# Softmax denominators taken from the Exp activation's accumulator instead of a ones column in V, with normalisation folded into the partial-output scaling on the Vector engine

A Trainium2 kernel in raw Bass, reviewed for correctness before it was run.

## The reference

~~~python
import numpy as np
import jax
import jax.numpy as jnp
def _softmax(x, axis=-1):
    return jax.nn.softmax(x, axis=axis)
def _gelu(x):
    return jax.nn.gelu(x, approximate=True)
def _silu(x):
    return jax.nn.silu(x)
def _sigmoid(x):
    return jax.nn.sigmoid(x)
def _layernorm(x, axis=-1, eps=1e-05):
    m = jnp.mean(x, axis=axis, keepdims=True)
    v = jnp.var(x, axis=axis, keepdims=True)
    return (x - m) / jnp.sqrt(v + eps)
def _scatter_add(tgt, idx, src, axis=0):
    return tgt.at[idx].add(src)
def _segment_sum(src, seg, n):
    return jax.ops.segment_sum(src, seg, n)
kernel_name = 'mk_sandwich_d1_jaxref_r2_2c6d74'
def setup_inputs(seed: int=0):
    np.random.seed(seed)
    _w = jnp.asarray
    def _L0_attn_setup():
        import jax, jax.numpy as jnp
        import numpy as np
        NUM_HEADS = 16
        key = jax.random.key(seed)
        ks = jax.random.split(key, 9)
        B, S, D = (2, 1024, 1024)
        scale = 1.0 / np.sqrt(D).astype(np.float32)
        x = jax.random.normal(ks[0], (B, S, D), jnp.float32)
        wq = jax.random.normal(ks[1], (D, D), jnp.float32) * scale
        wk = jax.random.normal(ks[2], (D, D), jnp.float32) * scale
        wv = jax.random.normal(ks[3], (D, D), jnp.float32) * scale
        wo = jax.random.normal(ks[4], (D, D), jnp.float32) * scale
        bq = jax.random.normal(ks[5], (D,), jnp.float32) * 0.02
        bk = jax.random.normal(ks[6], (D,), jnp.float32) * 0.02
        bv = jax.random.normal(ks[7], (D,), jnp.float32) * 0.02
        bo = jax.random.normal(ks[8], (D,), jnp.float32) * 0.02
        return {'x': x, 'wq': wq, 'bq': bq, 'wk': wk, 'bk': bk, 'wv': wv, 'bv': bv, 'wo': wo, 'bo': bo}
    _L0_attn_in = _L0_attn_setup()
    def _L0_ffn_setup():
        import jax, jax.numpy as jnp
        import numpy as np
        B, T, D = (4, 512, 1024)
        N, S, H = (8, 8, 8)
        ETA = 1.0
        key = jax.random.key(seed)
        ks = jax.random.split(key, 9)
        return {'x': jax.random.normal(ks[0], (B, T, D), jnp.float32), 'select_weight': jax.random.normal(ks[1], (N, D, S), jnp.float32) / D, 'select_mean_diff': jax.random.normal(ks[2], (N, D), jnp.float32) / D, 'imp_center': jax.random.normal(ks[3], (N,), jnp.float32), 'imp_slope': jax.random.normal(ks[4], (N,), jnp.float32) * 5.0, 'lora_update': jax.random.normal(ks[5], (N, D, H), jnp.float32) * 0.02, 'lora_degen': jax.random.normal(ks[6], (N, D, H), jnp.float32) * 0.02, 'bias_w': jax.random.normal(ks[7], (N, D), jnp.float32) * 0.02, 'debias_w': jax.random.normal(ks[8], (N, D), jnp.float32) * 0.02}
    _L0_ffn_in = _L0_ffn_setup()
    _d = {'L0_attn_x': _L0_attn_in['x'], 'L0_attn_wq': _L0_attn_in['wq'], 'L0_attn_bq': _L0_attn_in['bq'], 'L0_attn_wk': _L0_attn_in['wk'], 'L0_attn_bk': _L0_attn_in['bk'], 'L0_attn_wv': _L0_attn_in['wv'], 'L0_attn_bv': _L0_attn_in['bv'], 'L0_attn_wo': _L0_attn_in['wo'], 'L0_attn_bo': _L0_attn_in['bo'], 'L0_ffn_select_weight': _L0_ffn_in['select_weight'], 'L0_ffn_select_mean_diff': _L0_ffn_in['select_mean_diff'], 'L0_ffn_imp_center': _L0_ffn_in['imp_center'], 'L0_ffn_imp_slope': _L0_ffn_in['imp_slope'], 'L0_ffn_lora_update': _L0_ffn_in['lora_update'], 'L0_ffn_lora_degen': _L0_ffn_in['lora_degen'], 'L0_ffn_bias_w': _L0_ffn_in['bias_w'], 'L0_ffn_debias_w': _L0_ffn_in['debias_w']}
    _x0 = _d['L0_attn_x']
    _d['L0_attn_x'] = jax.random.normal(jax.random.fold_in(jax.random.key(seed), 1), (2, 2048, 1024), dtype=_x0.dtype)
    del _x0
    return _d
def reference(L0_attn_x, L0_attn_wq, L0_attn_bq, L0_attn_wk, L0_attn_bk, L0_attn_wv, L0_attn_bv, L0_attn_wo, L0_attn_bo, L0_ffn_select_weight, L0_ffn_select_mean_diff, L0_ffn_imp_center, L0_ffn_imp_slope, L0_ffn_lora_update, L0_ffn_lora_degen, L0_ffn_bias_w, L0_ffn_debias_w):
    def _L0_attn_ref(x, wq, bq, wk, bk, wv, bv, wo, bo):
        import jax, jax.numpy as jnp
        import numpy as np
        NUM_HEADS = 16
        B, S, D = x.shape
        H = NUM_HEADS
        hd = D // H
        inv_sqrt_hd = jnp.float32(1.0 / np.sqrt(hd))
        q = (x @ wq.T + bq).reshape(B, S, H, hd)
        k = (x @ wk.T + bk).reshape(B, S, H, hd)
        v = (x @ wv.T + bv).reshape(B, S, H, hd)
        scores = jnp.einsum('bqhd,bkhd->bhqk', q, k) * inv_sqrt_hd
        causal = jnp.triu(jnp.ones((S, S), dtype=bool), k=1)
        scores = jnp.where(causal[None, None, :, :], -jnp.inf, scores)
        probs = jax.nn.softmax(scores, axis=-1)
        attn = jnp.einsum('bhqk,bkhd->bqhd', probs, v).reshape(B, S, D)
        return attn @ wo.T + bo
    def _L0_ffn_ref(x, select_weight, select_mean_diff, imp_center, imp_slope, lora_update, lora_degen, bias_w, debias_w):
        import jax, jax.numpy as jnp
        import numpy as np
        B, T, D = (4, 512, 1024)
        N, S, H = (8, 8, 8)
        ETA = 1.0
        x_diff = x[:, None, :, :] - select_mean_diff[None, :, None, :]
        x_diff = x_diff / jnp.linalg.norm(x_diff, axis=3, keepdims=True)
        cont = jnp.einsum('nds,bntd->bnts', select_weight, x_diff) ** 2
        score = cont.sum(axis=-1)
        gate = jax.nn.sigmoid(imp_slope[None, :, None] * (score - imp_center[None, :, None]))
        sel_scale = gate.max(axis=1)[..., None]
        sel_idx = gate.argmax(axis=1)
        debias = jnp.take(debias_w, sel_idx, axis=0)
        bias = jnp.take(bias_w, sel_idx, axis=0)
        upd = jnp.take(lora_update, sel_idx, axis=0)
        dgn = jnp.take(lora_degen, sel_idx, axis=0)
        x_debias = x - debias
        mod_x = jnp.einsum('btdh,btd->bth', upd, x_debias)
        degen_up = jnp.einsum('btdh,bth->btd', dgn, mod_x)
        mod_x_bias = ETA * (bias + degen_up)
        return (1.0 - sel_scale) * x + sel_scale * mod_x_bias
    x = L0_attn_x
    x = x + _layernorm(_L0_attn_ref(_layernorm(x, axis=-1), L0_attn_wq, L0_attn_bq, L0_attn_wk, L0_attn_bk, L0_attn_wv, L0_attn_bv, L0_attn_wo, L0_attn_bo), axis=-1)
    x = x + _layernorm(_L0_ffn_ref(_layernorm(x, axis=-1), L0_ffn_select_weight, L0_ffn_select_mean_diff, L0_ffn_imp_center, L0_ffn_imp_slope, L0_ffn_lora_update, L0_ffn_lora_degen, L0_ffn_bias_w, L0_ffn_debias_w), axis=-1)
    return x
_drawn_inputs = setup_inputs
def setup_inputs(seed=0):
    import zlib
    import numpy as np
    out = dict(_drawn_inputs(seed))
    spreads = {}
    factors = {'L0_attn_bq': 4.513, 'L0_attn_bk': 8.0, 'L0_ffn_debias_w': 5.239}
    for name, (base, spread) in spreads.items():
        noise = np.random.default_rng([zlib.crc32(name.encode()), seed]).standard_normal(out[name].shape)
        drawn = base * np.exp(spread * noise) if base else spread * noise
        out[name] = jnp.asarray(drawn.astype(out[name].dtype))
    for name, factor in factors.items():
        out[name] = (out[name] * factor).astype(out[name].dtype)
    return out
~~~

## The kernel before

This version passed the check below.

Parts that the change does not touch are left out, as marked.

~~~python
import math
from collections import namedtuple
from contextlib import ExitStack
import concourse.bass as bass
from concourse import mybir
ALU = mybir.AluOpType
ACT = mybir.ActivationFunctionType
F32 = mybir.dt.float32
F16 = mybir.dt.float16
AX_X = mybir.AxisListType.X
P = 128
B, S, D, H = 2, 2048, 1024, 16
HD = D // H
BH = B * H
KT = D // P
EPS = 1e-5
QT = S // P
N_EXP, N_SEL, N_LOW = 8, 8, 8
FF = N_EXP * N_SEL + N_EXP * N_LOW + N_EXP
LOWS = N_EXP * N_LOW
BIAS_HI, BIAS_LO = LOWS, LOWS + 32
X_SCALE, W_SCALE, QKV_SCALE, P_SCALE = 2.0 ** 4, 2.0 ** 8, 2.0 ** 3, 2.0 ** 8
LOG_P_SCALE = math.log(P_SCALE)
PROJ_UNSCALE = QKV_SCALE / (X_SCALE * W_SCALE)
SOFTMAX_SCALE = HD ** -0.5 / QKV_SCALE ** 2
OUT_UNSCALE = 1.0 / (QKV_SCALE * W_SCALE)
FFN_SCALE = 2.0 ** 12
DOTS_UNSCALE = 1.0 / (X_SCALE * FFN_SCALE)
PAIRS = BH // 2
HALF_PAIRS = PAIRS // B
HEADS = (slice(0, HD), slice(HD, P))
W_COLS = KT * P + P
CHUNK = 8
ROUNDS = [(14, 0), (13, 1), (12, 2), (15, 7), (11, 3), (10, 4), (9, 5), (8, 6)]
FIRST_ROUNDS = [(8, 6), (9, 5), (10, 4), (11, 3), (12, 2), (13, 1), (14, 0), (15, 7)]
N_ROUND = len(ROUNDS)
SHORT_SLOTS = [3, 4, 5, 6, 0, 1, 2, 7]
# ... lines 38 to 48 left out
STEPS, FIRST_STEPS = steps(ROUNDS), steps(FIRST_ROUNDS)
# ... lines 50 to 52 left out
NSTEP = len(STEPS)
N_PART = 3 * N_ROUND
parts_before = lambda p, i: N_PART * p + sum(len(step.parts) for step in steps_of(p)[:i])
is_diagonal = lambda part: part[1] + part[2] == part[0] + 1
NTASK = 2 * NSTEP
LAG = 3
S_RING = 3
P_BLOCKS, HL_BLOCKS, PT_BLOCKS, T_RING = 24, 40, 40, 16
TASK_BLOCKS = [step.blocks for p in range(PAIRS) for step in steps_of(p) for h in range(2)]
# ... lines 62 to 70 left out
TURNED_STEPS = (7, 9, 11, 13, 15)
TURNED = [NTASK * (PAIRS - 1) + 2 * j + 1 for j in TURNED_STEPS]
split_before = lambda n: sum(m not in TURNED for m in range(n))
dmas_upto = lambda n: sum(m not in TURNED for m in range(n % T_RING, n + 1, T_RING))
P_AT, P_BEFORE = ring(P_BLOCKS)
HL_AT, HL_BEFORE = ring(HL_BLOCKS)
PT_AT, PT_BEFORE = ring(PT_BLOCKS)
N_UNIT = 12
UNITS = {"start": [(m, c) for c in range(4) for m in "vkq"],
# ... lines 80 to 88 left out
LATE_UNIT = 8
WO_SLOTS = [(p, i) for p in range(HALF_PAIRS, PAIRS - 2) for i in (1, 5, 7, 8, 10, 12, 14, 16)][1:]
WO_GAP = 4
# ... lines 92 to 98 left out
WO_STEPS = wo_places()
WO_LOAD_STEP = 5
KIND = {0: "first", PAIRS - 1: "last", PAIRS - 2: "prelast", HALF_PAIRS - 2: "pre", HALF_PAIRS - 1: "turn"}
order_of = lambda p: UNITS["start" if p == 0 else KIND.get(p - 1, "mid")]
WHICH = {"q": 0, "k": 1, "v": 2}
ATOMS = {"q": KT, "k": KT, "v": 4 * KT}
UNIT_STEPS = {"first": [1, 1, 2, 2, 1, 1, 1, 2, 1, 2, 1, 2], "mid": [1, 1, 1, 2, 1, 2, 1, 2, 1, 2, 1, 2],
              "pre": [1, 1, 1, 2, 1, 1, 1, 2, 2, 1, 2, 2], "turn": [1, 1, 1, 2, 1, 1, 1, 2, 2, 1, 2, 2],
              "prelast": [2] * LATE_UNIT, "last": [1, 1, 1, 2]}
UNIT_AT = {kind: [(u + (LATE_UNIT if kind == "last" else 0), i, n) for u, n in enumerate(counts) for i in range(n)]
           for kind, counts in UNIT_STEPS.items()}
units_of = lambda p: min(p + 1, PAIRS - 1)
SPLITS = {"mid": {2: "q", 5: "k", 14: "v"}, "pre": {2: "q", 13: "k", 16: "v"}, "turn": {2: "q", 13: "k", 16: "v"}}
# ... lines 112 to 115 left out
LN_TILES = S // P
NORM_STEPS = {tile: [divmod(7 * tile + i, NSTEP) for i in (2, 4, 6)] for tile in range(LN_TILES)}
def norm_tiles(p, i, part):
    return [tile for tile, at in NORM_STEPS.items() if at[part] == (p, i)]
TURN_CHUNKS = [0, 1, 3, 2]
TURN_TILES = [4 * c + i for c in TURN_CHUNKS for i in range(4)]
TURN_STEPS = {"pre": {i: n for n, i in enumerate((6, 7, 9, 10, 11, 13, 14, 16))},
              "turn": {i: 8 + n for n, i in enumerate((0, 1, 3, 4, 5, 7, 8, 9))}}
PE_TILES = 8
START_AT = {4: [0], 6: [1], 8: [2], 9: [3], 11: [4], 13: [5], 15: [6]}
FIRST_LATE = 7
FIRST_SPLITS = {0: "v", 1: "k", 2: "q"}
LAST_CHUNK = N_UNIT - 3
X_RING = 8
def units_ending(kind, i):
    return [u for u, part, n in UNIT_AT[kind][i:i + 1] if part == n - 1] if i >= 0 else []
def attend_phase(nc, x, w_pairs, mask_in, xn_scratch, wo_scratch, o_scratch, arena, fin):
    with ExitStack() as ctx:
        sb = lambda name, shape, dt: ctx.enter_context(nc.sbuf_tensor(name, shape, dt))
        sem = lambda name: ctx.enter_context(nc.semaphore(name))
# ... lines 136 to 141 left out
        nat = [sb(f"nat{i}", [P, 4, S], F16) for i in range(2)]
        v = [sb(f"v{i}", [P, QT, 2, 2, HD + 2], F16) for i in range(2)]
        probs = sb("probs", [P, P_BLOCKS * P], F32)
        hl = sb("hl", [P, 2 * HL_BLOCKS * P], F16)
        pt = sb("pt", [P, 2 * PT_BLOCKS, P], F16)
        neg_max = sb("neg_max", [P, N_ROUND, 3, 2], F32)
        exp_bias = sb("exp_bias", [P, N_ROUND, 3, 2], F32)
        bias_min = sb("bias_min", [P, 2], F32)
        factor = sb("factor", [P, 2, 2], F32)
        o_part = sb("o_part", [P, 2, 2, HD + 1], F32)
        o_long = sb("o_long", [P, 2, HD + 1], F32)
        inv_long = sb("inv_long", [P, 2], F32)
        inv_short = sb("inv_short", [P, 2], F32)
        o_rows = sb("o_rows", [P, 2, 4, 2, HD], F32)
        o_hl = sb("o_hl", [P, 2, 4, 2, 2 * HD], F16)
        mask = sb("mask", [P, P], F32)
        x_in, xn = fin["x_raw"], fin["x_pair"]
        wo_mean = sb("wo_mean", [P, KT], F32)
        row_mean = sb("row_mean", [P, 3], F32)
        stats = sb("stats_a", [P, 2, 6], F32)
        moments = sb("moments_a", [P, 2], F32)
        var_eps = sb("var_eps_a", [P, 1], F32)
        rstd = sb("rstd_a", [P, 2], F32)
        odd_mean = sb("odd_mean", [P, 1], F32)
        odd_square = sb("odd_square", [P, 1], F32)
        eps = sb("eps_a", [P, 1], F32)
        minus_half = sb("minus_half_a", [P, 1], F32)
        s_ps, o_ps, u_ps = fin["s_ps"], fin["o_ps"], fin["u_ps"]
        o_acc = o_ps[:, 0:6 * (HD + 1)].rearrange("p (a h f) -> p a h f", a=3, h=2)
        consts_loaded = sem("consts_loaded_a")
        set_done = sem("set_done_a")
        pool_set = sem("pool_set")
        zeros_set = sem("zeros_set")
        xn_stored = sem("xn_stored")
        x_loaded = [sem(f"x_loaded{i}") for i in range(X_RING + 1)]
        stats_done = sem("stats_done_a")
        moments_done = sem("moments_done_a")
        odd_mean_done = sem("odd_mean_done")
        odd_square_done = sem("odd_square_done")
        first_ps_done = sem("first_ps_done")
        var_done = sem("var_done_a")
        rstd_done = sem("rstd_done_a")
# ... lines 184 to 202 left out
        pt_done = [sem(f"pt_done{i}") for i in range(T_RING)]
        pv_done = sem("pv_done")
        turned_done = sem("turned_done")
        turned_hi_done = sem("turned_hi_done")
        turned_lo_done = sem("turned_lo_done")
        min_done = sem("min_done")
        factor_done = sem("factor_done")
        part_done = sem("part_done")
        inv_short_done = sem("inv_short_done")
        sum_done = sem("sum_done")
        inv_long_done = sem("inv_long_done")
        short_done = sem("short_done")
        long_done = sem("long_done")
        o_hi_done = sem("o_hi_done")
        o_lo_done = sem("o_lo_done")
        o_stored = fin["o_stored"]
        mix_set = sem("mix_set")
        fin_loaded = sem("fin_loaded")
        rows_loaded = sem("rows_loaded")
# ... lines 222 to 258 left out
        def dst_of(p, m, c, part):
            if m == "v":
                return v[p % 2][:, 4 * c:4 * c + 4, part, :, 0:HD]
            return nat[p % 2][:, 2 * WHICH[m] + part, c * 512:(c + 1) * 512]
        def first_step(p, r):
            return sum(step.round < r for step in steps_of(p))
        def half_done(p):
# ... lines 266 to 296 left out
        def _(sp):
# ... lines 298 to 319 left out
            def store_rows(p, half):
                sp.wait_ge(o_lo_done, 2 * p + half + 1)
                for which in range(2):
                    first = min(slot_of(rounds_of(p)[r][which]) for r in range(4 * half, 4 * half + 4))
# ... lines 324 to 407 left out
        def _(pe):
            def scores(p, i):
# ... lines 410 to 412 left out
                if n >= S_RING - 1:
                    pe.wait_ge(exp_done, n + 2 - S_RING)
                qk = nat[p % 2]
                q_hi, q_lo, k_hi, k_lo = range(4)
# ... lines 417 to 429 left out
            def times_v(p, i, h):
# ... lines 431 to 436 left out
                    pe.wait_ge(turned_lo_done, turned_count(n, 2))
                else:
                    pe.wait_ge(pt_done[n % T_RING], 16 * dmas_upto(n))
                if step.opens and h == 0 and done >= 1:
                    pe.wait_ge(part_done, done)
                    pe.wait_ge(short_done, done)
                blocks = [(k0 + k, acc) for t, k0, nb, acc in step.parts for k in range(nb)]
                for at, (k, acc) in enumerate(blocks):
                    hi, lo = pt_of(n)[:, at, :], pt_of(n)[:, step.blocks + at, :]
                    v_hi, v_lo = (v[p % 2][:, k, part, h, 0:HD + 1] for part in range(2))
                    dst = o_acc[:, acc, h, :]
                    first = step.opens and h == 0 and at == 0
                    last = step.closes and h == 1 and at == step.blocks - 1
                    nc.tensor.matmul(dst, lo, v_hi, start=first, stop=False)
                    nc.tensor.matmul(dst, hi, v_lo, start=False, stop=False)
                    mm = nc.tensor.matmul(dst, hi, v_hi, start=False, stop=last)
                mm.then_inc(pv_done, 1)
            def turn_probs(n, half):
                if turned_count(n, half) == 0:
                    pe.wait_ge(full_done, N_UNIT * PAIRS)
                else:
                    pe.wait_ge(turned_lo_done, turned_count(n, half))
                pe.wait_ge(exp_done, n + 1)
                for k in range(4):
                    at = (4 * half + k) * P
# ... lines 462 to 530 left out
            transpose_first(5)
            project(0, 1, KT // 2, KT)
            project(0, 2, 0, KT // 4)
            transpose_first(6)
            project(0, 2, KT // 4, KT // 2)
            transpose_first(7)
            project(0, 2, KT // 2, KT)
            for u in range(3, LAST_CHUNK):
                project(0, u, 0, ATOMS[order_of(0)[u][0]])
            pe.wait_ge(set_done, 2)
            pe.wait_ge(full_done, LAST_CHUNK)
            for i in range(LAG):
                scores(0, i)
                project(0, LAST_CHUNK + i, 0, ATOMS[order_of(0)[LAST_CHUNK + i][0]])
            pairs(body)
            pe.wait_ge(exp_done, NTASK * PAIRS)
            pe.wait_ge(wo_loaded, 16 * KT)
            pe.wait_ge(fin["ot_loaded"][0], 16)
            for h in range(2):
                project_half(nc, fin, 0, h)
        @block.vector
        def _(dve):
            for i in range(2):
                nc.vector.memset(v[i][:].rearrange("p t l h f -> p (t l h f)"), 0.0).then_inc(zeros_set, 1)
            dve.wait_ge(zeros_set, 2)
            for i in range(2):
                nc.vector.memset(v[i][:, :, 0, :, HD:HD + 1], 1.0).then_inc(set_done, 1)
            def norm_stats(i, tile, loaded, n):
                dve.wait_ge(loaded, 16 * (n + 1))
                for h in range(2):
                    last = nc.vector.bn_stats(stats[:, h, :], tile[:, h * 512:(h + 1) * 512])
                last.then_inc(stats_done, 1)
                dve.wait_ge(stats_done, stats_before(i) + 1)
                if i >= 1:
                    done = i - 1 if i < LN_TILES else i
                    dve.wait_ge(rstd_done, done)
# ... lines 567 to 597 left out
            def unit_full(p, u):
# ... lines 599 to 604 left out
                if m == "v":
                    nc.vector.scalar_tensor_tensor(full[u % 2][:].rearrange("p (t f) -> p t f", t=4),
                                                   bank.rearrange("p (t f) -> p t f", t=4), PROJ_UNSCALE,
                                                   bv_row[:].unsqueeze(1).broadcast_to([P, 4, P]), ALU.mult,
                                                   ALU.add).then_inc(full_done, 1)
                else:
                    nc.vector.tensor_scalar(full[u % 2][:], bank, PROJ_UNSCALE,
                                            bias_cols[:, WHICH[m]:WHICH[m] + 1], ALU.mult, ALU.add).then_inc(full_done, 1)
            def row_max(p, i):
                step, n = steps_of(p)[i], NTASK * p + 2 * i
# ... lines 615 to 621 left out
                for h in range(2):
                    for part, first, end in places:
                        if is_diagonal(part):
                            last = s_ps[(n + h) % S_RING][:, end - P:end]
                            nc.vector.tensor_tensor(last, last, mask[:], ALU.add).then_inc(mask_done, 1)
                    for (t, k0, nb, acc), first, end in places:
                        if is_diagonal((t, k0, nb, acc)):
                            masked += 1
                            dve.wait_ge(mask_done, masked)
                        nc.vector.tensor_reduce(neg_max[:, step.round, acc, h:h + 1], s_ps[(n + h) % S_RING][:, first:end],
                                                AX_X, ALU.max, negate=True).then_inc(max_done, 1)
                    for (t, k0, nb, acc), first, end in places:
                        found += 1
                        dve.wait_ge(max_done, found)
                        nc.vector.tensor_scalar(exp_bias[:, step.round, acc, h:h + 1], neg_max[:, step.round, acc, h:h + 1],
                                                SOFTMAX_SCALE, LOG_P_SCALE, ALU.mult, ALU.add).then_inc(bias_done, 1)
            def row_min(p, r):
                n = N_ROUND * p + r
                dve.wait_ge(bias_done, 2 * parts_before(p, first_step(p, r) + 2))
                if n >= 1:
                    dve.wait_ge(factor_done, n)
                nc.vector.tensor_reduce(bias_min[:], exp_bias[:, r, 0:2, :].rearrange("p c h -> p h c"), AX_X,
                                        ALU.min).then_inc(min_done, 1)
            def output_read(p, r):
                n = N_ROUND * p + r
                dve.wait_ge(pv_done, NTASK * p + 2 * first_step(p, r + 1))
                dve.wait_ge(factor_done, n + 1)
                if n >= 1:
                    dve.wait_ge(sum_done, n)
                nc.vector.tensor_tensor(o_part[:], o_acc[:, 0:2], factor[:].unsqueeze(3).broadcast_to([P, 2, 2, HD + 1]),
                                        ALU.mult).then_inc(part_done, 1)
                nc.vector.reciprocal(inv_short[:], o_acc[:, 2, :, HD]).then_inc(inv_short_done, 1)
                dve.wait_ge(inv_short_done, n + 1)
                if n >= 4:
                    dve.wait_ge(o_lo_done, n // 4)
                nc.vector.tensor_tensor(o_rows[:, 1, slot_of(rounds_of(p)[r][1]) % 4], o_acc[:, 2, :, 0:HD],
                                        inv_short[:].unsqueeze(2).broadcast_to([P, 2, HD]), ALU.mult).then_inc(
                    short_done, 1)
            def output_sum(p, r):
                n = N_ROUND * p + r
                dve.wait_ge(part_done, n + 1)
                if n >= 1:
                    dve.wait_ge(long_done, n)
                nc.vector.tensor_reduce(o_long[:], o_part[:].rearrange("p c h f -> p h f c"), AX_X, ALU.add).then_inc(
                    sum_done, 1)
                dve.wait_ge(sum_done, n + 1)
                nc.vector.reciprocal(inv_long[:], o_long[:, :, HD]).then_inc(inv_long_done, 1)
            def turned_low(n, half):
                dve.wait_ge(turned_hi_done, turned_count(n, half) + 1)
                nc.vector.tensor_tensor(turned_pt(n, 1, half), turned_ps(), turned_pt(n, 0, half), ALU.subtract).then_inc(
                    turned_lo_done, 1)
            def wo_part(k, part):
                raw, mean = x_in[:], wo_mean[:, k:k + 1]
                if part == 0:
                    dve.wait_ge(wo_raw_loaded, 16 * (k + 1))
                    nc.vector.tensor_reduce(mean, raw, AX_X, ALU.add).then_inc(wo_sum_done, 1)
                    dve.wait_ge(wo_sum_done, k + 1)
                    nc.vector.tensor_scalar(mean, mean, 1.0 / D, None, ALU.mult).then_inc(wo_mean_done, 1)
# ... lines 680 to 703 left out
            def body(p, kind):
                for i in range(NSTEP):
# ... lines 706 to 708 left out
                    if evacuate:
                        output_read(*done)
                    if opens:
                        row_min(p, r)
                    step = step_of(p, i, kind)
                    if step:
                        row_max(*step)
                    if evacuate:
                        output_sum(*done)
                    split = next_split(p, i - 1)
                    if split:
                        split_weight(*split)
                    for u in units_ending(kind, i):
                        unit_full(units_of(p), u)
                    for tile in norm_tiles(p, i, 0):
                        norm_stats(LN_TILES + tile, x_in[:], x_loaded[X_RING], tile)
                    for tile in norm_tiles(p, i, 1):
                        norm_apply(LN_TILES + tile, x_in[:])
                    for tile in norm_tiles(p, i, 2):
# ... lines 728 to 731 left out
                    if kind == "last":
                        for n, half in turned_at(i):
                            turned_low(n, half)
                        if i == 6:
                            dve.wait_ge(unit_done, N_UNIT * PAIRS)
                            nc.vector.memset(fin["mix_w2"][:], 0.0).then_inc(mix_set, 1)
                            nc.vector.memset(fin["bias"][:], 0.0).then_inc(mix_set, 1)
                        for n, row in enumerate(("bo_row", "degen", "bias")):
                            if i == 12 + n:
# ... lines 741 to 771 left out
        def _(act):
            def xn_high(i, tile, out):
                act.wait_ge(x_norm_done, i + 1)
                nc.scalar.activation(out[:, 0:D], tile, ACT.Copy, scale=X_SCALE).then_inc(xn_hi_done, 1)
            def split_weight(p, m):
                if p == 0:
# ... lines 778 to 781 left out
                raw = w_raw[:] if p else first_raw[m]
                nc.scalar.activation(w[:, WHICH[m], 0, :], raw[:, 0:KT * P], ACT.Copy, scale=W_SCALE).then_inc(
                    w_hi_done, 1)
            def unit_high(p, u):
                m, c = order_of(p)[u]
                act.wait_ge(full_done, N_UNIT * p + u + 1)
                if m == "v" and p >= 2:
                    act.wait_ge(pv_done, NTASK * (p - 1))
                if m != "v" and p >= 2:
                    act.wait_ge(s_done, NTASK * (p - 1))
                nc.scalar.activation(dst_of(p, m, c, 0), shaped(m, full[u % 2]), ACT.Copy).then_inc(unit_hi_done, 1)
            def exponentials(p, i, h):
                step, n = steps_of(p)[i], NTASK * p + 2 * i + h
                act.wait_ge(bias_done, 2 * parts_before(p, i) + (h + 1) * len(step.parts))
                for old in P_BEFORE[n]:
                    if old in TURNED:
                        act.wait_ge(turned_done, turned_count(old, 2))
                    else:
                        act.wait_ge(p_lo_done, split_before(old) + 1)
                at = 0
                for t, k0, nb, acc in step.parts:
                    cols = slice(at, at + nb * P)
                    last = nc.scalar.activation(probs_of(n)[:, cols], s_ps[n % S_RING][:, cols], ACT.Exp,
                                                bias=exp_bias[:, step.round, acc, h:h + 1], scale=SOFTMAX_SCALE)
                    at += nb * P
                last.then_inc(exp_done, 1)
                for old in HL_BEFORE[n]:
                    if old not in TURNED:
                        act.wait_ge(pt_done[old % T_RING], 16 * dmas_upto(old))
                if n in TURNED:
                    return
                act.wait_ge(exp_done, n + 1)
                nc.scalar.activation(hl_of(n, 0), probs_of(n), ACT.Copy).then_inc(p_hi_done, 1)
            def turned_high(n, half):
                act.wait_ge(turned_done, turned_count(n, half) + 1)
                act.wait_ge(pv_done, max(PT_BEFORE[n]) + 1)
                nc.scalar.activation(turned_pt(n, 0, half), turned_ps(), ACT.Copy).then_inc(turned_hi_done, 1)
            def chunk_factors(p, r):
                n = N_ROUND * p + r
                act.wait_ge(min_done, n + 1)
                if n >= 1:
                    act.wait_ge(part_done, n)
                for h in range(2):
                    last = nc.scalar.activation(factor[:, :, h], exp_bias[:, r, 0:2, h], ACT.Exp,
                                                bias=bias_min[:, h:h + 1], scale=-1.0)
                last.then_inc(factor_done, 1)
            def rows_high(n):
                act.wait_ge(short_done, 4 * n + 4)
                act.wait_ge(long_done, 4 * n + 4)
                if n >= 1:
                    act.wait_ge(o_stored, 32 * n)
                nc.scalar.activation(o_hl[:, :, :, 0].rearrange("p w t c -> p (w t) c"),
                                     o_rows[:].rearrange("p w t h f -> p (w t) (h f)"), ACT.Copy).then_inc(o_hi_done, 1)
            def row_sum(n, row):
                act.wait_ge(rows_loaded, 16 * len(fin["row_loads"]))
                nc.scalar.activation(fin["mix_w1"][:], row, ACT.Copy, scale=1.0 / D,
                                     accum_out=row_mean[:, n:n + 1]).then_inc(fin_mean_done, 1)
            def ffn_high(n):
                bias_hi, bias_lo = slice(BIAS_HI, BIAS_HI + N_EXP), slice(BIAS_LO, BIAS_LO + N_EXP)
# ... lines 841 to 844 left out
                act.wait_ge(fin_loaded, 16 * len(fin["loads"]))
                nc.scalar.activation(fin[to][rows], fin[raw][rows], ACT.Copy, scale=scale).then_inc(ffn_hi_done, 1)
            def body(p, kind):
                for i in range(NSTEP):
# ... lines 849 to 880 left out
            def odd_stats(i):
# ... lines 882 to 885 left out
                nc.scalar.activation(first_square, x_first[i % X_RING], ACT.Copy, scale=-1.0 / D,
                                     accum_out=odd_mean[:]).then_inc(odd_mean_done, 1)
                act.wait_ge(odd_mean_done, i // 2 + 1)
                nc.scalar.activation(first_square, x_first[i % X_RING], ACT.Square, bias=odd_mean[:],
                                     accum_out=odd_square[:]).then_inc(odd_square_done, 1)
            def first_high(i):
                if i < PE_TILES:
                    act.wait_ge(first_ps_done, i + 1)
                    nc.scalar.activation(first_xt(i, 0), first_ps(i), ACT.Copy, scale=X_SCALE).then_inc(xn_hi_done, 1)
                else:
                    if i >= PE_TILES + 4:
# ... lines 897 to 924 left out
        def _(pool):
            nc.gpsimd.memset(eps[:], EPS).then_inc(pool_set, 1)
            nc.gpsimd.memset(minus_half[:], -0.5).then_inc(pool_set, 1)
            pool.wait_ge(pool_set, 2)
            def norm_scale(i):
                if i >= 1:
                    pool.wait_ge(rstd_done, i)
                if by_scalar(i):
                    pool.wait_ge(odd_square_done, i // 2 + 1)
                    nc.gpsimd.tensor_scalar(var_eps[:], odd_square[:], 1.0 / D, EPS, ALU.mult, ALU.add).then_inc(var_done, 1)
                else:
                    pool.wait_ge(moments_done, stats_before(i) + 1)
                    nc.gpsimd.tensor_tensor(var_eps[:], moments[:, 1:2], eps[:], ALU.add).then_inc(var_done, 1)
                pool.wait_ge(var_done, i + 1)
                if i >= 2:
                    pool.wait_ge(x_norm_done, i - 1)
                nc.gpsimd.tensor_tensor(rstd[:, i % 2:i % 2 + 1], var_eps[:], minus_half[:], ALU.pow).then_inc(rstd_done, 1)
            def probs_low(p, i, h):
                n = NTASK * p + 2 * i + h
                if n in TURNED:
                    return
                pool.wait_ge(p_hi_done, split_before(n) + 1)
                nc.gpsimd.tensor_tensor(hl_of(n, 1), probs_of(n), hl_of(n, 0), ALU.subtract).then_inc(p_lo_done, 1)
            def unit_low(p, u):
                m, c = order_of(p)[u]
                pool.wait_ge(unit_hi_done, N_UNIT * p + u + 1)
                nc.gpsimd.tensor_tensor(dst_of(p, m, c, 1), shaped(m, full[u % 2]), dst_of(p, m, c, 0),
                                        ALU.subtract).then_inc(unit_lo_done, 1)
            def long_rows(p, r):
                n = N_ROUND * p + r
                pool.wait_ge(inv_long_done, n + 1)
                if n >= 4:
                    pool.wait_ge(o_lo_done, n // 4)
                nc.gpsimd.tensor_tensor(o_rows[:, 0, slot_of(rounds_of(p)[r][0]) % 4], o_long[:, :, 0:HD],
                                        inv_long[:].unsqueeze(2).broadcast_to([P, 2, HD]), ALU.mult).then_inc(
                    long_done, 1)
            def rows_low(n):
                pool.wait_ge(o_hi_done, n + 1)
                hi, lo = (o_hl[:, :, :, part].rearrange("p w t c -> p (w t) c") for part in range(2))
                nc.gpsimd.tensor_tensor(lo, o_rows[:].rearrange("p w t h f -> p (w t) (h f)"), hi, ALU.subtract).then_inc(
                    o_lo_done, 1)
            def body(p, kind):
                for i in range(NSTEP):
                    step = step_of(p, i, kind)
                    if steps_of(p)[i].opens and (p or i):
                        long_rows(*((p, steps_of(p)[i].round - 1) if i else (p - 1, N_ROUND - 1)))
                    if step:
                        probs_low(*step, 0)
                    if i == half_done(p) or i == 0 and p > 0:
                        rows_low(2 * p + (0 if i else -1))
                    for u in units_ending(kind, i - 1):
                        unit_low(units_of(p), u)
                    if step:
                        probs_low(*step, 1)
                    if i == NSTEP - 1:
                        for u in units_ending(kind, i):
                            unit_low(units_of(p), u)
                    for tile in norm_tiles(p, i, 0):
                        norm_scale(LN_TILES + tile)
                if kind == "last":
                    long_rows(p, N_ROUND - 1)
                    rows_low(2 * p + 1)
            norm_scale(0)
            norm_scale(1)
            for j in range(LN_TILES // 2):
                for u in START_AT.get(2 * j - 1, []):
                    unit_low(0, u)
                if 2 * j + 2 < LN_TILES:
                    norm_scale(2 * j + 2)
                for u in START_AT.get(2 * j, []):
# ... lines 995 to 1006 left out
def finish_inputs(nc, ctx, x, o_scratch, wo, b_o, ident_in, ffn_in, ffn_probe, ffn_mix, own_in, rank_in, center, slope):
    arena = ctx.enter_context(nc.sbuf_tensor("arena", [P, 2 * KT * S], F16))
# ... lines 1009 to 1017 left out
    outer = lambda name, shape, dt: ctx.enter_context(nc.sbuf_tensor(name, shape, dt))
    sem = lambda name: ctx.enter_context(nc.semaphore(name))
    psum = lambda name, cols: ctx.enter_context(nc.psum_tensor(name, [P, cols], F32))
# ... lines 1021 to 1025 left out
    fin = dict(
# ... lines 1027 to 1036 left out
        ident=ctx.enter_context(nc.sbuf_tensor("ident_bc", [P, P], F32)),
# ... lines 1038 to 1057 left out
    def load_o(sp, m):
        if m % QT == 0:
            sp.wait_ge(fin["o_stored"], 32 * 2 * HALF_PAIRS * (m // QT + 1))
        sp.dma_start_transpose(fin["ot"][m % 3], fin["o_view"][m // QT, slot_of(m % QT)]).then_inc(fin["ot_loaded"][m % 3], 16)
    def load_x(sp, m):
        sp.dma_start(fin["x_first"][m % 3], fin["x_view"][m // QT, m % QT]).then_inc(fin["x_loaded"][m % 3], 16)
# ... lines 1064 to 1082 left out
def finish_phase(nc, fin, out):
    with ExitStack() as ctx:
        sb = lambda name, shape, dt: ctx.enter_context(nc.sbuf_tensor(name, shape, dt))
        sem = lambda name: ctx.enter_context(nc.semaphore(name))
        ring = lambda n, name, shape, dt: [sb(f"{name}{i}", shape, dt) for i in range(n)]
        NT = B * QT
        HALF = 512
        halves = [slice(0, HALF), slice(HALF, D)]
        SEL, LOW, DIF = slice(0, 64), slice(64, 128), slice(128, 136)
        DIST_SCALE = X_SCALE ** 2 / D
# ... lines 1093 to 1174 left out
        LAST = NT - 1
# ... lines 1176 to 1288 left out
        def _(dve):
# ... lines 1290 to 1293 left out
            def attention_out(m, h):
# ... lines 1295 to 1298 left out
                nc.vector.scalar_tensor_tensor(attn[m % 2][:, halves[h]], proj_ps[m % 2][h][:], OUT_UNSCALE,
                                               bo_row[:, halves[h]], ALU.mult, ALU.add).then_inc(attn_done, 1)
            def residual(m):
                dve.wait_ge(attn_rstd_done, m + 1)
# ... lines 1303 to 1306 left out
                nc.vector.scalar_tensor_tensor(x1[m % X1][:], attn[m % 2][:], attn_rstd[m % SC][:], x_in[m % XIN],
                                               ALU.mult, ALU.add).then_inc(x1_done, 1)
            def last_low():
                for h in range(2):
# ... lines 1311 to 1319 left out
            GATE_STEPS = 18
# ... lines 1321 to 1327 left out
            def gate_logits(m):
# ... lines 1329 to 1332 left out
                nc.vector.scalar_tensor_tensor(dist, dots_ps[:, DIF], -2.0 * DOTS_UNSCALE * DIST_SCALE, offsets[:, DIF],
                                               ALU.mult, ALU.add).then_inc(dots_read, 1)
                settled()
                dve.wait_ge(dots_read, m + 1)
# ... lines 1337 to 1381 left out
            def ffn_out(m):
# ... lines 1383 to 1386 left out
                nc.vector.scalar_tensor_tensor(y[m % 2][:], x2[m % X2][:], sel_rest[m % 2][:], mixed[m % 2][:], ALU.mult,
                                               ALU.add).then_inc(y_done, 1)
            def last_residual(m):
                dve.wait_ge(y_rstd_done, m + 1)
                if m >= 2:
                    dve.wait_ge(stored[m % 2], 16 * (m // 2))
                if m < LAST:
                    nc.vector.scalar_tensor_tensor(result[m % 2][:], y[m % 2][:], y_rstd[m % SC][:], x1[m % X1][:],
                                                   ALU.mult, ALU.add).then_inc(result_done, 1)
                else:
                    for h in range(2):
                        nc.vector.scalar_tensor_tensor(result[m % 2][:, halves[h]], y[m % 2][:, halves[h]],
                                                       y_rstd[m % SC][:], x1[m % X1][:, halves[h]], ALU.mult,
                                                       ALU.add).then_inc(result_done, 1)
            def step(m, has):
                if m == 0:
# ... lines 1403 to 1435 left out
        def _(act):
            def sum_squares(n, tile, to, done):
                nc.scalar.activation(square[n][:], tile, ACT.Square, accum_out=to).then_inc(done, 1)
            def attention_squares(m):
                act.wait_ge(attn_done, 2 * m + 2)
# ... lines 1441 to 1443 left out
            def x1_moments(m):
# ... lines 1445 to 1448 left out
                nc.scalar.activation(square[0][:], x1[m % X1][:], ACT.Copy, scale=-1.0 / D,
                                     accum_out=neg_mean[m % SC][:]).then_inc(x1_mean_done, 1)
                act.wait_ge(x1_mean_done, m + 1)
                nc.scalar.activation(square[0][:], x1[m % X1][:], ACT.Square, bias=neg_mean[m % SC][:],
                                     accum_out=x1_sum[m % SC][:]).then_inc(x1_sum_done, 1)
            def x2_norm(m):
                act.wait_ge(shift_done, m + 1)
# ... lines 1456 to 1458 left out
                nc.scalar.activation(x2[m % X2][:], x1[m % X1][:], ACT.Identity, bias=shift[m % SC][:],
                                     scale=x1_rstd[m % SC][:]).then_inc(x2_done, 1)
            def x2_high(m):
                act.wait_ge(x2_done, m + 1)
# ... lines 1463 to 1470 left out
            def gate_exp(m):
                act.wait_ge(logit_done, m + 1)
                nc.scalar.activation(select[:, 6, :], select[:, 5, :], ACT.Exp, scale=-1.0).then_inc(gate_exp_done, 1)
            def mix_transposed(m):
                act.wait_ge(mix_ps_done, m + 1)
# ... lines 1476 to 1478 left out
            def ffn_gated(m):
                for h in range(2):
# ... lines 1481 to 1483 left out
                    nc.scalar.activation(mixed[m % 2][:, halves[h]], ffn_ps[h][:], ACT.Copy,
                                         scale=sel_out[m % 2][:]).then_inc(mixed_done, 1)
            def y_squares(m):
                act.wait_ge(y_done, m + 1)
# ... lines 1488 to 1547 left out
def attention_ffn(nc, x, w_pairs, w_o, b_o, ffn_in, ffn_probe, ffn_mix, center, slope, ident, mask, own,
                  rank, out):
    xn_scratch = nc.dram_tensor("xn_scratch", (S // P, P, 2 * D), F16, kind="Internal").ap()
    wo_scratch = nc.dram_tensor("wo_scratch", (KT, P, 2 * D), F16, kind="Internal").ap()
    o_scratch = nc.dram_tensor("o_scratch", (B, QT, P, KT, 2 * P), F16, kind="Internal").ap()
# ... lines 1553 to 1556 left out
def kernel(L0_attn_x, L0_attn_wq, L0_attn_bq, L0_attn_wk, L0_attn_bk, L0_attn_wv, L0_attn_bv, L0_attn_wo, L0_attn_bo,
# ... lines 1558 to 1592 left out
    for name, array in arrays.items():
        array = np.ascontiguousarray(array)
        given[f"in_{name}"] = array
        aps.append(nc.dram_tensor(f"in_{name}", array.shape, mybir.dt.from_np(array.dtype), kind="ExternalInput").ap())
    aps.append(nc.dram_tensor("out", (B * S, D), F32, kind="ExternalOutput").ap())
# ... lines 1598 to 1601 left out
~~~

## The change

The attention phase no longer carries a column of ones in V to obtain row sums. The Exp activations write each part's row sum through `accum_out` into `prob_sum`. A new Vector step, `output_gain`, combines those sums with the chunk factors into a per-chunk `gain` before the P·V products finish. The outputs then need only one scaling by `gain` and one add over the two chunks. This drops the V memsets, one column per matmul, and the Pool engine's `long_rows` step.

~~~diff
--- before.py
+++ after.py
@@ -147,10 +147,13 @@
         neg_max = sb("neg_max", [P, N_ROUND, 3, 2], F32)
         exp_bias = sb("exp_bias", [P, N_ROUND, 3, 2], F32)
         bias_min = sb("bias_min", [P, 2], F32)
         factor = sb("factor", [P, 2, 2], F32)
-        o_part = sb("o_part", [P, 2, 2, HD + 1], F32)
-        o_long = sb("o_long", [P, 2, HD + 1], F32)
+        o_part = sb("o_part", [P, 2, 2, HD], F32)
+        prob_sum = sb("prob_sum", [P, N_ROUND, 3, 2], F32)
+        part_sum = sb("part_sum", [P, 2, 2], F32)
+        long_sum = sb("long_sum", [P, 2], F32)
+        gain = sb("gain", [P, 2, 2], F32)
         inv_long = sb("inv_long", [P, 2], F32)
         inv_short = sb("inv_short", [P, 2], F32)
         o_rows = sb("o_rows", [P, 2, 4, 2, HD], F32)
         o_hl = sb("o_hl", [P, 2, 4, 2, 2 * HD], F16)
@@ -166,13 +169,11 @@
         odd_square = sb("odd_square", [P, 1], F32)
         eps = sb("eps_a", [P, 1], F32)
         minus_half = sb("minus_half_a", [P, 1], F32)
         s_ps, o_ps, u_ps = fin["s_ps"], fin["o_ps"], fin["u_ps"]
-        o_acc = o_ps[:, 0:6 * (HD + 1)].rearrange("p (a h f) -> p a h f", a=3, h=2)
+        o_acc = o_ps[:, 0:6 * HD].rearrange("p (a h f) -> p a h f", a=3, h=2)
         consts_loaded = sem("consts_loaded_a")
-        set_done = sem("set_done_a")
         pool_set = sem("pool_set")
-        zeros_set = sem("zeros_set")
         xn_stored = sem("xn_stored")
         x_loaded = [sem(f"x_loaded{i}") for i in range(X_RING + 1)]
         stats_done = sem("stats_done_a")
         moments_done = sem("moments_done_a")
@@ -208,9 +209,11 @@
         min_done = sem("min_done")
         factor_done = sem("factor_done")
         part_done = sem("part_done")
         inv_short_done = sem("inv_short_done")
-        sum_done = sem("sum_done")
+        part_sum_done = sem("part_sum_done")
+        long_sum_done = sem("long_sum_done")
+        gain_done = sem("gain_done")
         inv_long_done = sem("inv_long_done")
         short_done = sem("short_done")
         long_done = sem("long_done")
         o_hi_done = sem("o_hi_done")
@@ -442,9 +445,9 @@
                     pe.wait_ge(short_done, done)
                 blocks = [(k0 + k, acc) for t, k0, nb, acc in step.parts for k in range(nb)]
                 for at, (k, acc) in enumerate(blocks):
                     hi, lo = pt_of(n)[:, at, :], pt_of(n)[:, step.blocks + at, :]
-                    v_hi, v_lo = (v[p % 2][:, k, part, h, 0:HD + 1] for part in range(2))
+                    v_hi, v_lo = (v[p % 2][:, k, part, h, 0:HD] for part in range(2))
                     dst = o_acc[:, acc, h, :]
                     first = step.opens and h == 0 and at == 0
                     last = step.closes and h == 1 and at == step.blocks - 1
                     nc.tensor.matmul(dst, lo, v_hi, start=first, stop=False)
@@ -536,9 +539,8 @@
             transpose_first(7)
             project(0, 2, KT // 2, KT)
             for u in range(3, LAST_CHUNK):
                 project(0, u, 0, ATOMS[order_of(0)[u][0]])
-            pe.wait_ge(set_done, 2)
             pe.wait_ge(full_done, LAST_CHUNK)
             for i in range(LAG):
                 scores(0, i)
                 project(0, LAST_CHUNK + i, 0, ATOMS[order_of(0)[LAST_CHUNK + i][0]])
@@ -549,13 +551,8 @@
             for h in range(2):
                 project_half(nc, fin, 0, h)
         @block.vector
         def _(dve):
-            for i in range(2):
-                nc.vector.memset(v[i][:].rearrange("p t l h f -> p (t l h f)"), 0.0).then_inc(zeros_set, 1)
-            dve.wait_ge(zeros_set, 2)
-            for i in range(2):
-                nc.vector.memset(v[i][:, :, 0, :, HD:HD + 1], 1.0).then_inc(set_done, 1)
             def norm_stats(i, tile, loaded, n):
                 dve.wait_ge(loaded, 16 * (n + 1))
                 for h in range(2):
                     last = nc.vector.bn_stats(stats[:, h, :], tile[:, h * 512:(h + 1) * 512])
@@ -641,32 +638,45 @@
                 if n >= 1:
                     dve.wait_ge(factor_done, n)
                 nc.vector.tensor_reduce(bias_min[:], exp_bias[:, r, 0:2, :].rearrange("p c h -> p h c"), AX_X,
                                         ALU.min).then_inc(min_done, 1)
+            def output_gain(p, r):
+                n = N_ROUND * p + r
+                dve.wait_ge(exp_done, NTASK * p + 2 * first_step(p, r + 1))
+                dve.wait_ge(factor_done, n + 1)
+                if n >= 1:
+                    dve.wait_ge(gain_done, n)
+                    dve.wait_ge(part_done, n)
+                    dve.wait_ge(short_done, n)
+                nc.vector.tensor_tensor(part_sum[:], prob_sum[:, r, 0:2, :], factor[:], ALU.mult).then_inc(part_sum_done, 1)
+                nc.vector.reciprocal(inv_short[:], prob_sum[:, r, 2, :]).then_inc(inv_short_done, 1)
+                dve.wait_ge(part_sum_done, n + 1)
+                nc.vector.tensor_reduce(long_sum[:], part_sum[:].rearrange("p c h -> p h c"), AX_X, ALU.add).then_inc(
+                    long_sum_done, 1)
+                dve.wait_ge(long_sum_done, n + 1)
+                nc.vector.reciprocal(inv_long[:], long_sum[:]).then_inc(inv_long_done, 1)
+                dve.wait_ge(inv_long_done, n + 1)
+                nc.vector.tensor_tensor(gain[:], factor[:], inv_long[:].unsqueeze(1).broadcast_to([P, 2, 2]),
+                                        ALU.mult).then_inc(gain_done, 1)
             def output_read(p, r):
                 n = N_ROUND * p + r
                 dve.wait_ge(pv_done, NTASK * p + 2 * first_step(p, r + 1))
-                dve.wait_ge(factor_done, n + 1)
+                dve.wait_ge(gain_done, n + 1)
+                dve.wait_ge(inv_short_done, n + 1)
                 if n >= 1:
-                    dve.wait_ge(sum_done, n)
-                nc.vector.tensor_tensor(o_part[:], o_acc[:, 0:2], factor[:].unsqueeze(3).broadcast_to([P, 2, 2, HD + 1]),
+                    dve.wait_ge(long_done, n)
+                nc.vector.tensor_tensor(o_part[:], o_acc[:, 0:2], gain[:].unsqueeze(3).broadcast_to([P, 2, 2, HD]),
                                         ALU.mult).then_inc(part_done, 1)
-                nc.vector.reciprocal(inv_short[:], o_acc[:, 2, :, HD]).then_inc(inv_short_done, 1)
-                dve.wait_ge(inv_short_done, n + 1)
                 if n >= 4:
                     dve.wait_ge(o_lo_done, n // 4)
-                nc.vector.tensor_tensor(o_rows[:, 1, slot_of(rounds_of(p)[r][1]) % 4], o_acc[:, 2, :, 0:HD],
+                nc.vector.tensor_tensor(o_rows[:, 1, slot_of(rounds_of(p)[r][1]) % 4], o_acc[:, 2],
                                         inv_short[:].unsqueeze(2).broadcast_to([P, 2, HD]), ALU.mult).then_inc(
                     short_done, 1)
             def output_sum(p, r):
                 n = N_ROUND * p + r
                 dve.wait_ge(part_done, n + 1)
-                if n >= 1:
-                    dve.wait_ge(long_done, n)
-                nc.vector.tensor_reduce(o_long[:], o_part[:].rearrange("p c h f -> p h f c"), AX_X, ALU.add).then_inc(
-                    sum_done, 1)
-                dve.wait_ge(sum_done, n + 1)
-                nc.vector.reciprocal(inv_long[:], o_long[:, :, HD]).then_inc(inv_long_done, 1)
+                nc.vector.tensor_reduce(o_rows[:, 0, slot_of(rounds_of(p)[r][0]) % 4],
+                                        o_part[:].rearrange("p c h f -> p h f c"), AX_X, ALU.add).then_inc(long_done, 1)
             def turned_low(n, half):
                 dve.wait_ge(turned_hi_done, turned_count(n, half) + 1)
                 nc.vector.tensor_tensor(turned_pt(n, 1, half), turned_ps(), turned_pt(n, 0, half), ALU.subtract).then_inc(
                     turned_lo_done, 1)
@@ -714,8 +724,10 @@
                     if step:
                         row_max(*step)
                     if evacuate:
                         output_sum(*done)
+                    if steps_of(p)[i].closes:
+                        output_gain(p, r)
                     split = next_split(p, i - 1)
                     if split:
                         split_weight(*split)
                     for u in units_ending(kind, i):
@@ -801,9 +813,10 @@
                 at = 0
                 for t, k0, nb, acc in step.parts:
                     cols = slice(at, at + nb * P)
                     last = nc.scalar.activation(probs_of(n)[:, cols], s_ps[n % S_RING][:, cols], ACT.Exp,
-                                                bias=exp_bias[:, step.round, acc, h:h + 1], scale=SOFTMAX_SCALE)
+                                                bias=exp_bias[:, step.round, acc, h:h + 1], scale=SOFTMAX_SCALE,
+                                                accum_out=prob_sum[:, step.round, acc, h:h + 1])
                     at += nb * P
                 last.then_inc(exp_done, 1)
                 for old in HL_BEFORE[n]:
                     if old not in TURNED:
@@ -819,9 +832,9 @@
             def chunk_factors(p, r):
                 n = N_ROUND * p + r
                 act.wait_ge(min_done, n + 1)
                 if n >= 1:
-                    act.wait_ge(part_done, n)
+                    act.wait_ge(gain_done, n)
                 for h in range(2):
                     last = nc.scalar.activation(factor[:, :, h], exp_bias[:, r, 0:2, h], ACT.Exp,
                                                 bias=bias_min[:, h:h + 1], scale=-1.0)
                 last.then_inc(factor_done, 1)
@@ -949,26 +962,16 @@
                 m, c = order_of(p)[u]
                 pool.wait_ge(unit_hi_done, N_UNIT * p + u + 1)
                 nc.gpsimd.tensor_tensor(dst_of(p, m, c, 1), shaped(m, full[u % 2]), dst_of(p, m, c, 0),
                                         ALU.subtract).then_inc(unit_lo_done, 1)
-            def long_rows(p, r):
-                n = N_ROUND * p + r
-                pool.wait_ge(inv_long_done, n + 1)
-                if n >= 4:
-                    pool.wait_ge(o_lo_done, n // 4)
-                nc.gpsimd.tensor_tensor(o_rows[:, 0, slot_of(rounds_of(p)[r][0]) % 4], o_long[:, :, 0:HD],
-                                        inv_long[:].unsqueeze(2).broadcast_to([P, 2, HD]), ALU.mult).then_inc(
-                    long_done, 1)
             def rows_low(n):
                 pool.wait_ge(o_hi_done, n + 1)
                 hi, lo = (o_hl[:, :, :, part].rearrange("p w t c -> p (w t) c") for part in range(2))
                 nc.gpsimd.tensor_tensor(lo, o_rows[:].rearrange("p w t h f -> p (w t) (h f)"), hi, ALU.subtract).then_inc(
                     o_lo_done, 1)
             def body(p, kind):
                 for i in range(NSTEP):
                     step = step_of(p, i, kind)
-                    if steps_of(p)[i].opens and (p or i):
-                        long_rows(*((p, steps_of(p)[i].round - 1) if i else (p - 1, N_ROUND - 1)))
                     if step:
                         probs_low(*step, 0)
                     if i == half_done(p) or i == 0 and p > 0:
                         rows_low(2 * p + (0 if i else -1))
@@ -981,9 +984,8 @@
                             unit_low(units_of(p), u)
                     for tile in norm_tiles(p, i, 0):
                         norm_scale(LN_TILES + tile)
                 if kind == "last":
-                    long_rows(p, N_ROUND - 1)
                     rows_low(2 * p + 1)
             norm_scale(0)
             norm_scale(1)
             for j in range(LN_TILES // 2):
~~~

## The check

The check is the build for the chip, then a run in the instruction-level simulator with its race detector on. The run must end, and the outputs must be finite and agree with the reference within bounds. The ways it can end:

A. it passes
B. a data race: two accesses to the same memory (SBUF, PSUM or DRAM) that nothing orders, a PSUM bank conflict among them
C. a semaphore race: a wait that different increments can meet, or an increment or clear that is not ordered with a wait and can change what the wait sees
D. deadlock or hang: instructions wait on each other for ever, whether the build finds the cycle, the simulator stops, or the run times out
E. NaN or inf turns up in an output or on the way
F. wrong values: finite, but they differ from the reference by more than the check allows
G. a read of memory that was never written or still holds another tile's data, or an access out of bounds
H. the build refuses the kernel: no space, an operand or instruction that the hardware rules do not allow, or a check of the builder such as low-precision accumulation
I. the chip stops the program with an error

## The review, before the run

**`prob_sum`, one write per element.** `N_PART = 3 * N_ROUND` gives three parts per round, and each part has its own `acc`. The `(15, 7)` round, for example, splits into 8 + 8 + 8 blocks. Each `prob_sum[:, round, acc, h]` is therefore written by exactly one Exp per pair, and no sum is split over two instructions. The kernel already uses `accum_out` together with a pointer bias in `odd_stats`, overwriting each time.

**`prob_sum`, read after write.** `output_gain` waits `exp_done >= NTASK * p + 2 * first_step(p, r + 1)`, which covers both heads of every step up to the closing one. `exp_done` rises once per task, on the last part. ACT order covers the earlier parts, as it already did for `probs`.

**`prob_sum`, reuse in the next pair.** Exp of pair p+1 waits on `bias_done` from a `row_max` that follows `output_gain(p, r)` in DVE order. Round 0 is read at step 1 and rewritten no earlier than the lookahead at step 14. `chunk_factors` also waits on `gain_done`. Ordered.

**Vector-to-Vector hazards.** The Trainium skill's VectorE page says queue order alone does not make a same-engine read after write safe, so each new small buffer needs a wait.
- `part_sum`, `long_sum` and `inv_long` each have a wait between producer and consumer. Their reuse is covered by the previous call's waits and by `gain_done >= n`.
- `gain` and `inv_short` are rewritten only after `part_done >= n` and `short_done >= n`. They are read after `gain_done` and `inv_short_done` reach n+1.
- `o_part` is rewritten after `long_done >= n`, now raised by the reduce that reads it. That reduce waits `part_done >= n + 1`.

**`factor`.** It is read twice in `output_gain`, and the second read raises `gain_done`. ACT waits `gain_done >= n` before rewriting it. `output_read` no longer reads it, so moving off `part_done` is correct.

**`o_rows`, long half.** The writer moves from Pool to DVE, and `output_sum` has no `o_lo_done` wait of its own. `output_read` for the same n runs earlier on the same queue and does `dve.wait_ge(o_lo_done, n // 4)`, so the slot is free. `rows_high` still waits for both `short_done` and `long_done` at 4n+4. `rows_low` follows `o_hi_done`.

**Semaphores.** `long_done` has one incrementer, DVE, once per round. `gain_done`, `part_sum_done`, `long_sum_done`, `inv_short_done` and `inv_long_done` also rise once per round from DVE. Three semaphores go and three arrive.

**V without memsets.** The matmul reads only `0:HD`. `dst_of` covers 0:HD for both parts, both heads and all 16 blocks, so the unwritten pad columns are never read.

**PSUM.** `o_acc` shrinks from 390 to 384 columns. One `start` per round with later groups overwriting is unchanged. The PSUM page's limit of one PSUM tensor input per Vector instruction holds: `o_acc` is paired with SBUF `gain` or `inv_short`.

**Shapes.** `gain` [P,2,2] broadcasts over HD against `o_acc[:, 0:2]`. `inv_long` broadcasts over the chunk axis. The reduce `p h f c` yields [P,2,64], matching the `o_rows` slice.

**Numerics.** The denominator is now the fp32 sum of unrounded probabilities rather than hi+lo, a difference near the split's own rounding. The largest chunk has factor 1 and contains a probability of 256, so no reciprocal sees zero.

**Least trusted place: the wait `factor_done >= n + 1` in `output_gain`.** It moved from the opening of round r+1 to the closing step of round r, ahead of that step's `unit_full` and `turned_low`. The placement of `chunk_factors` in ACT's body is not shown. If it ran in the closing step behind a `unit_high` that needs that step's `unit_full`, the two engines would wait on each other. `row_min` is issued at the opening step, and every round has at least two steps (14 in seven rounds, 3 in the eighth). With `chunk_factors` in the opening step, everything ahead of it on ACT needs only Vector work from earlier steps or the opening step. The `exp_done` wait is harmless: `row_max` three steps ahead already implies those Exps.

Hidden uses of removed names such as `set_done` or `sum_done` would fail the build, but nothing shown suggests any.

Chances: A 80%, B 5%, C 1%, D 6%, E 1%, F 3%, G 2%, H 2%, I 0%.

Forecast: A

## The result

The version passed the check. It also gave the right result on a Trainium2 chip.

## Why

The version passed with the race detector on and was right on a Trainium2 chip. No variant with a part left out was run, so every "would have" below is not run.

**The row sums.** `prob_sum` is `[P, N_ROUND, 3, 2]`, and each Exp writes its own element, `accum_out=prob_sum[:, step.round, acc, h:h + 1]`. With `N_PART = 3 * N_ROUND`, a round has exactly three parts, one per `acc`, so no sum needs two Exps.

The round index matters. Scores and Exps run up to `LAG = 3` steps ahead of P·V. A buffer of `[P, 3, 2]` could have been overwritten by the next round's Exps before `output_gain` read it.

`output_gain` waits `exp_done` up to `NTASK * p + 2 * first_step(p, r + 1)`, which counts both heads of every step of the round. One step fewer would have left the closing step's sums without a wait of their own in `output_gain`, resting on other waits, such as those behind the `row_max` three steps ahead while such a step remains.

**The chain of small Vector results.** `part_sum`, `long_sum`, `inv_long` and `gain` are made on one engine, each from the one before. Each link has its wait:
- `dve.wait_ge(part_sum_done, n + 1)`
- `dve.wait_ge(long_sum_done, n + 1)`
- `dve.wait_ge(inv_long_done, n + 1)`
- `dve.wait_ge(gain_done, n + 1)`, in `output_read`

Dropping any of them would have left a read after write on Vector queue order alone.

**`factor`.** Its last reader is now the multiplication that makes `gain`, and that instruction raises `gain_done`. `chunk_factors` therefore waits `act.wait_ge(gain_done, n)`. Waiting on `part_sum_done` there would by itself have covered only the first read and left the second to whatever order `min_done` carries. The old `part_done` would still have covered both reads, since `output_read` waits for `gain_done` before it raises `part_done`.

**`gain`, `inv_short` and `o_part`.** They are single buffers. `output_gain` waits `part_done >= n` and `short_done >= n` before it writes over the first two. `output_read` waits `long_done >= n` before it writes over `o_part`, and `long_done` is now raised by the reduce that reads `o_part`.

**`o_rows`.** The long half is now written by Vector in `output_sum`, which has no wait on `o_lo_done`. The wait `dve.wait_ge(o_lo_done, n // 4)` stands in `output_read` for the same `n`, earlier in the same queue. `rows_high` still needs `short_done` and `long_done` at `4 * n + 4`. Without that wait neither half of `o_rows` would have had a wait of its own on Vector against the reads of the previous group. The two steps cannot be swapped, because `output_sum` waits on the `part_done` that `output_read` raises.

**V without memsets.** The matmuls read `v[p % 2][:, k, part, h, 0:HD]`, and `dst_of` writes `0:HD`. The two pad columns stay unwritten and unread. `o_acc` shrinks from 390 to 384 columns together with the operand.

**The earlier wait on `factor_done`.** In the Vector queue `row_min` stands in a round's opening step and `output_gain` in its closing step, so the instruction that raises `min_done` is issued before the wait is reached. ScalarE can then reach `chunk_factors` unless something ahead of it needs later Vector work. Its place in ScalarE's `body` is in lines left out. The run shows that no cycle exists, not which line prevents one.

**Numbers.** The denominator was the sum of the fp16 high and low halves and is now the fp32 sum of the Exp results. The agreement shows this is within the bounds; the margin and the effect on run time are not shown.

## On a chip

The Trainium skill's VectorE page reports that, with no semaphore between them, a small per-partition statistic, the accumulator output of ScalarE included, can be read stale by the next instruction on the same engine on silicon. Here the code puts a wait on each such link, though `exp_done` is raised by the last Exp of a task alone, so the sums of a task's earlier parts rest on ScalarE's order as well, and the result states that the chip gave the right answer; other seeds and repeated runs are not shown.

## The review in hindsight

The forecast of A was right. The deciding step was taking each new small buffer in turn, finding the wait between its producer and consumer, and then the wait before its reuse. The `o_rows` step mattered most: it saw that `output_sum` has no `o_lo_done` wait of its own and found the cover in `output_read`, earlier in the same queue.

One argument was wider than the code allows. The review says the `exp_done` wait is harmless because "`row_max` three steps ahead already implies those Exps". In the last step of the last pair no later step remains, and the Exps of that step cannot be implied by their own `row_max`. There the wait holds Vector until those Exps finish, and it is safe only if they need nothing that Vector issues afterwards. The review did not trace that case. The run closes it.

The review named the `factor_done` wait as the least trusted place and gave its condition, `chunk_factors` in the opening step. It rightly left that as a risk rather than a fault.

## What to carry to other kernels

When a result is taken from another producer, list the readers of every buffer again and check that each reuse is still ordered after the last reader, as `factor`'s is through `gain_done`. Check that a per-trip side output such as an accumulator has a slot for every trip that can run ahead. When a wait moves earlier in a queue, trace what the other engine must finish first, and do it separately for the last trips, where the lookahead ends.
